# A change to a kernel

A Trainium2 kernel in raw Bass. Each change is traced through the code before it is run; then its result is given, and at the end why.

## The inputs

The reference program's inputs, by name, type and shape:

~~~text
x: float32 [4, 256, 256]
ctx_1024: float32 [4, 256, 128]
g_xattn: float32 [1]
g_ffn: float32 [1]
L0_xattn_in_proj_w: float32 [256, 128]
L0_xattn_conv_w: float32 [256, 4]
L0_xattn_conv_b: float32 [256]
L0_xattn_x_proj_w: float32 [40, 256]
L0_xattn_dt_proj_w: float32 [256, 8]
L0_xattn_dt_proj_b: float32 [256]
L0_xattn_A_log: float32 [256, 16]
L0_xattn_D: float32 [256]
L0_ffn_w_gate: float32 [1024, 256]
L0_ffn_w_up: float32 [1024, 256]
L0_ffn_w_down: float32 [256, 1024]
~~~

## The kernel

This version passes the check below. Parts that the changes do not touch are left out, as marked.

~~~python
import math
from contextlib import ExitStack
import concourse.bass as bass
from concourse import mybir
F32 = mybir.dt.float32
BF16 = mybir.dt.bfloat16
ALU = mybir.AluOpType
ACT = mybir.ActivationFunctionType
AX = mybir.AxisListType
P = 128
B, L, E = 4, 256, 256
DM, DS, DR, DC = 128, 16, 8, 4
I = 1024
HALF = E // P
LC = L // P
NI = I // P
NB = 2
STEPS = DS // NB
DVE_DRIVES = 2
AHEAD = 4
RING = 4
STATES = 3
LN_EPS = 1e-5
Q_EPS = 1e-5
QB = 128.0
# ... lines 26 to 32 stand in the diff
    def begin(self, eng, batch):
        self.eng, self.base, self.count = eng, batch * self.per_batch, 0
        return self
    def __call__(self, ins):
        self.count += 1
        ins.then_inc(self.sem, 1)
        self.eng.wait_ge(self.sem, self.base + self.count)
    def end(self):
        assert self.count == self.per_batch, (self.count, self.per_batch)
def gated_ssm_ffn(nc, x, ctx_1024, g_xattn, g_ffn, in_proj_w, conv_w, conv_b, x_proj_w, dt_proj_w, dt_proj_b,
                  A_log, D, w_gate, w_up, w_down, ident, hadamard, out):
    stack = ExitStack()
    with stack:
        def sb(name, shape, dt=F32):
            return stack.enter_context(nc.sbuf_tensor(name, shape, dt))
        def sem(name):
            return stack.enter_context(nc.semaphore(name))
        xs = sb("xs", [P, B, LC, E])
        ctxs = sb("ctxs", [P, B, LC, DM])
        ctxT = sb("ctxT", [DM, B, L])
        id32 = sb("id32", [P, P])
        id16 = sb("id16", [P, P], BF16)
        had = sb("had", [P, P])
        sel = sb("sel", [3 * 2 * DS, 2 * DS], BF16)
        inw = sb("inw", [P, HALF, DM])
# ... lines 58 to 66 stand in the diff
        dskip = sb("dskip", [P, HALF])
        alog = sb("alog", [P, HALF, DS])
        aneg = sb("aneg", [P, HALF, DS])
# ... lines 70 to 75 left out
        zero_c = sb("zero_c", [P, 1])
        st1 = sb("st1", [P, B * LC, 6])
        mv1 = sb("mv1", [P, B * LC, 2])
# ... lines 79 to 83 left out
        szT = sb("szT", [P, LC, E])
        conv = sb("conv", [P, HALF, L])
        u = sb("u", [P, 3, HALF, L])
# ... lines 87 to 93 stand in the diff
        spr = sb("spr", [P, HALF, L])
        spm = spa
        delta = sb("delta", [P, 2, HALF, L])
        du = sb("du", [P, 2, HALF, L])
        diag = sb("diag", [P, HALF, P])
        Bs = sb("Bs", [P, DVE_DRIVES, NB, L])
# ... lines 100 to 115 left out
        inw0T = xn[:, 0]
# ... lines 117 to 126 left out
        drive = hT.rearrange("p t a c -> p (t a c)").rearrange("p (m h n l) -> p m h n l", m=DVE_DRIVES, h=HALF, n=NB)
# ... lines 128 to 141 left out
        BC, GP, UP = (stack.enter_context(nc.psum_tensor(n, [P, 2 * 512], F32)) for n in ("BC", "GP", "UP"))
        PB, PC = BC[:, 0:512], BC[:, 512:1024]
        PY = stack.enter_context(nc.psum_tensor("PY", [P, 512], F32))
        yg = PY[:].rearrange("p (c e) -> p c e", c=LC)
# ... lines 146 to 152 stand in the diff
        ld_consts, ld_ctx0, ld_inw, ld_taps, ld_small, ld_ctx, ld_x, ld_had, ld_gate = (
# ... lines 154 to 171 stand in the diff
        dve_yg = sem("dve_yg")
        pe_drive, pe_BT, act_BT, pe_duT, act_duT = (
            sem(n) for n in ("pe_drive", "pe_BT", "act_BT", "pe_duT", "act_duT"))
        act_high, act_high0, pool_diag = sem("act_high"), sem("act_high0"), sem("pool_diag")
        dve_r2, act_xn, dve_ainv, act_xr = (sem(n) for n in ("dve_r2", "act_xn", "dve_ainv", "act_xr"))
        dve_stat2, act_r2, dve_q, pe_qT, dve_qT, pe_gate, pe_up, act_sg, dve_mul, act_qT, act_q2T = (
            sem(n) for n in ("dve_stat2", "act_r2", "dve_q", "pe_qT", "dve_qT", "pe_gate", "pe_up", "act_sg", "dve_mul",
                          "act_qT", "act_q2T"))
        pool_fold, pe_tp, act_tp, pe_h, dve_sc, act_tq, dve_q2, pe_q2T, dve_q2T, pe_dn, dve_out = (
            sem(n) for n in ("pool_fold", "pe_tp", "act_tp", "pe_h", "dve_sc", "act_tq", "dve_q2", "pe_q2T", "dve_q2T",
# ... lines 182 to 184 left out
        dve_front_link = Chain(sem("dve_front_link"), 3)
        dve_once = sem("dve_once")
        act_r2_link = Chain(sem("act_r2_link"), 1)
        act_sp_link = Chain(sem("act_sp_link"), 1)
        pool_stage = sem("pool_stage")
        dve_split_link = Chain(sem("dve_split_link"), 1)
        dve_gs, dve_dq = sem("dve_gs"), sem("dve_dq")
        dve_ln_link = Chain(sem("dve_ln_link"), 6)
        dve_sc_link = Chain(sem("dve_sc_link"), 2)
        block = stack.enter_context(nc.Block())
        def front_bank(n):
            return bank4 if n < 2 else X
        def BT_part(n):
            return (X if n == 0 else front_bank(n))[:, L:L + LC * DS]
        def duT_bank(n):
            return bank4 if n == 1 else X
        def dt_bank(n):
            return bank5 if n < 2 else X
        def gateT_bank(k):
            return bank6 if k == 0 else X
        def tokens_bank(f):
            return bank6 if f == 0 else X
# ... lines 207 to 220 left out
        def du_of(n, eng, ops):
            if n >= 2:
                eng.wait_ge(pe_duT, n - 1)
            eng.wait_ge(delta_ready, n + 1)
            ops.tensor_tensor(du[:, n % 2], delta[:, n % 2], u[:, n % 3], ALU.mult).then_inc(du_ready, 1)
        def softplus_tail(n, eng, ops, link, part):
            if part == 0:
                eng.wait_ge(act_sp, n + 1)
                link(ops.tensor_scalar(spm[:], spe[:], 1.0, 1.0, ALU.mult, ALU.add))
                link(ops.tensor_scalar(spm[:], spm[:], 1.0, -1.0, ALU.mult, ALU.add))
# ... lines 231 to 237 stand in the diff
                du_of(n, eng, ops)
                link.end()
        def fold_last(t, eng, ops, cols, done):
            eng.wait_ge(dve_mul, LC * (B - 1) + t + 1)
            for i in range(FOLDS):
# ... lines 243 to 247 left out
                if i + 1 < FOLDS:
                    eng.wait_ge(done, FOLDS * t + i + 1)
        @block.sync
        def _(sp):
            cr = tiles(ctx_1024)
            sp.dma_start(ctxs[:, 0], cr[:, 0:LC]).then_inc(ld_ctx0, 16)
            sp.dma_start(inw[:], in_proj_w.rearrange("(h p) d -> p h d", p=P)).then_inc(ld_inw, 16)
# ... lines 255 to 269 stand in the diff
                         w_down.rearrange("(o p) i -> p o i", p=P)).then_inc(ld_w[2], 16)
            sp.dma_start(had[:], hadamard).then_inc(ld_had, 16)
            for b in range(B):
                for t in range(LC):
                    sp.wait_ge(dve_out, LC * b + t + 1)
                    sp.dma_start(tiles(out)[:, LC * b + t], ot[:, t]).then_inc(stored[t], 16)
            for t in range(LC):
                sp.wait_ge(stored[t], 16 * B)
        @block.tensor
        def _(pe):
            def setup():
# ... lines 281 to 284 left out
                last.then_inc(pe_setup, 1)
                pe.wait_ge(ld_inw, 16)
# ... lines 287 to 315 stand in the diff
                        last = nc.tensor.transpose((PC if at < 512 else PY)[:, at % 512:at % 512 + P], ctxs[:, b, c], id32[:])
                last.then_inc(pe_setup, 1)
            def B_rows(m):
                pe.wait_ge(dve_split, 1)
                pe.wait_ge(act_high0, 1)
# ... lines 321 to 327 stand in the diff
                last.then_inc(pe_B, 1)
            def drive_rows(m, h):
                pe.wait_ge(pool_drive, drives_before(m + 1))
                if m > DVE_DRIVES:
                    pe.wait_ge(dve_scan, HALF * (m - 1) + h + 1)
# ... lines 333 to 339 stand in the diff
                                                   driveT[:, m % RING, c, n, P * h:P * (h + 1)], id32[:])
                last.then_inc(pe_drive, 1)
            def B_T(n):
                for c in range(LC):
                    for h in range(HALF):
                        last = nc.tensor.matmul(BT_part(n)[:, DS * c:DS * (c + 1)], u[:, n % 3, h, P * c:P * (c + 1)],
                                                xpwT[:, h, 0:DS], start=(h == 0), stop=(h == HALF - 1))
                return last
            def du_T(n):
# ... lines 349 to 364 left out
            def C_rows(m):
                b, j = divmod(m, STEPS)
                pe.wait_ge(dve_split, b + 1)
                pe.wait_ge(act_high0, b + 1)
# ... lines 369 to 375 stand in the diff
                last.then_inc(pe_C, 1)
# ... lines 377 to 400 left out
            def in_proj(n, h):
# ... lines 402 to 411 stand in the diff
                    pe.wait_ge(act_szT, n - 1)
                for d in range(DC):
# ... lines 414 to 416 left out
                if h == HALF - 1:
                    last.then_inc(pe_xin, 1)
# ... lines 419 to 439 stand in the diff
                    pe.wait_ge(dve_split, n + 1)
# ... lines 441 to 453 stand in the diff
                    pe.wait_ge(act_duT, B)
                    pe.wait_ge(act_qT, k - 1)
                for h in range(HALF):
                    for c in range(LC):
                        last = nc.tensor.transpose(gateT_bank(k)[:, E * c + P * h:E * c + P * (h + 1)],
                                                   sz[:, h, P * c:P * (c + 1)], id32[:])
                last.then_inc(pe_szT, 1)
# ... lines 461 to 565 left out
            def weight_sum():
                pe.wait_ge(wabs_done, 3)
                pe.wait_ge(act_szT, 1)
                nc.tensor.matmul(bank6[:, 0:3], onesf[:], wsum[:], start=True, stop=True).then_inc(pe_wsum, 1)
            def weight_T(i):
                m, part = divmod(i, 2)
# ... lines 572 to 576 left out
                if i == 1:
                    pe.wait_ge(act_spread, 2)
                bk = (bank6 if i % 2 == 0 else bank5).bitcast(BF16)
                for k in range(8):
                    if m < 2:
                        blk = wq[:, m].rearrange("p (a h c) -> p h a c", a=NI, h=HALF)[:, part, k, :]
                    else:
                        a, oh = 4 * part + k // 2, k % 2
                        blk = wq[:, m].rearrange("p (o a c) -> p o a c", o=HALF, a=NI)[:, oh, a, :]
# ... lines 586 to 604 stand in the diff
                old, new, front = p >= 0, f >= 0, n < B
                for s in range(STEPS):
# ... lines 607 to 616 left out
                    if g + 1 < B * STEPS:
# ... lines 618 to 638 stand in the diff
                            in_proj(n, 0)
# ... lines 640 to 699 left out
        def _(act):
# ... lines 701 to 706 stand in the diff
            def copy_B(m):
                act.wait_ge(pe_B, m + 1)
                nc.scalar.copy(Bs[:, m], PB.rearrange("p (n l) -> p n l", n=NB)).then_inc(act_B, 1)
            def decays(m):
                b, j = divmod(m, STEPS)
                act.wait_ge(delta_ready, b + 1)
                if m >= RING:
                    act.wait_ge(dve_scan, HALF * (m - RING + 1))
                for h in range(HALF):
# ... lines 716 to 722 stand in the diff
                else:
                    act.wait_ge(pe_xdbl, n + 1)
                if n >= 2:
                    act.wait_ge(pool_drive, drives_before(STEPS * (n - 1)))
                nc.scalar.copy(BT[:, n % 2], BT_part(n).rearrange("p (c k) -> p c k", c=LC)).then_inc(act_BT, 1)
            def copy_duT(n):
                act.wait_ge(pe_duT, n + 1)
                if n >= 2:
# ... lines 731 to 744 stand in the diff
                else:
                    act.wait_ge(act_conv, n - 1)
# ... lines 747 to 749 left out
                    nc.scalar.activation(u[:, n % 3], conv[:], ACT.Silu, bias=zero_c[:]).then_inc(act_u, 1)
            def silu_z(n):
# ... lines 752 to 754 left out
                nc.scalar.activation(sz[:], zn[:], ACT.Silu, bias=zero_c[:]).then_inc(act_sz, 1)
            def high_pieces(n):
                act.wait_ge(pe_xdbl, n + 1)
                if n >= 1:
# ... lines 759 to 779 stand in the diff
                act.wait_ge(pe_szT, k + 1)
                if k >= 1:
                    act.wait_ge(dve_x2, k)
                nc.scalar.activation(szT[:], gateT_bank(k).rearrange("p (c e) -> p c e", c=LC), ACT.Copy,
                                     scale=tg[:, 0:1]).then_inc(act_szT, 1)
            def rstd2(f):
                link = act_r2_link.begin(act, f)
# ... lines 787 to 790 left out
            def second_norm(f):
                act.wait_ge(dve_r2, f + 1)
                for c in range(LC):
                    last = nc.scalar.activation(xn[:, c], x2[:, f % 2, c], ACT.Identity, bias=mr2[:, c:c + 1],
                                                scale=rn2[:, c:c + 1])
# ... lines 796 to 825 left out
                nc.scalar.preload_act_table_set("natural_log_exp_and_others")
# ... lines 827 to 880 stand in the diff
                p, f, n = k - 2, k - 1, k + 2
                old, new, front = p >= 0, f >= 0, n < B
                for s in range(STEPS):
                    g = STEPS * k + s
# ... lines 885 to 891 stand in the diff
                            quant_down(p, 0)
# ... lines 893 to 905 left out
                    if s == 5:
                        if old:
# ... lines 908 to 914 stand in the diff
                        decays(g + AHEAD)
                    if s == 0:
                        if 1 <= k < B - 1:
                            softplus(k + 1)
# ... lines 919 to 926 stand in the diff
                    if s == 3:
# ... lines 928 to 960 left out
        def _(pool):
            def drives(m):
                b, j = divmod(m, STEPS)
                pool.wait_ge(act_BT, b + 1)
                pool.wait_ge(act_duT, b + 1)
                if m >= RING + DVE_DRIVES:
                    pool.wait_ge(pe_drive, HALF * drives_before(m - RING + 1))
                for c in range(LC):
                    for n in range(NB):
                        last = nc.gpsimd.tensor_scalar(driveT[:, m % RING, c, n], duT[:, b % 2, c],
                                                       BT[:, b % 2, c, NB * j + n:NB * j + n + 1], 1.0, ALU.mult, ALU.mult)
                last.then_inc(pool_drive, 1)
# ... lines 973 to 992 left out
            def weight_scale(m):
                pool.wait_ge(dve_winv, 1)
# ... lines 995 to 1001 stand in the diff
            nc.gpsimd.memset(onesf[:], 1.0)
            nc.gpsimd.memset(magic_c[:], MAGIC).then_inc(consts, 1)
            for r in range(RING):
                last = nc.gpsimd.memset(decay[:, r, :, :, 0:1], 0.0)
            last.then_inc(decay_zeroed, 1)
            pool.wait_ge(ld_consts, 16)
            pool.wait_ge(ld_conv, 16 * 2)
# ... lines 1009 to 1018 stand in the diff
                for s in range(STEPS):
                    g = STEPS * k + s
# ... lines 1021 to 1028 left out
                    if s == 1:
                        if k == 0:
                            pool_front_link.begin(pool, 0)
                            for part in range(3):
                                softplus_tail(1, pool, nc.gpsimd, pool_front_link, part)
                        if 1 <= k < B - 1:
# ... lines 1035 to 1045 stand in the diff
                    if s == 5:
# ... lines 1047 to 1061 left out
        def _(dve):
            once = [0]
            def link_once(ins):
                once[0] += 1
                ins.then_inc(dve_once, 1)
                dve.wait_ge(dve_once, once[0])
            def newton(link, r, v, tmp):
                link(nc.vector.scalar_tensor_tensor(out=tmp, in0=r, scalar=-0.5, in1=v, op0=ALU.mult, op1=ALU.mult))
# ... lines 1070 to 1078 stand in the diff
                    force = drive_bank(h)
                if g >= STATES:
                    dve.wait_ge(dve_prod, g - STATES + 1)
                nc.vector.tensor_tensor_scan(
# ... lines 1083 to 1114 stand in the diff
                if g >= RING:
                    dve.wait_ge(pe_acc, g - RING + 1)
                nc.vector.tensor_tensor(
                    prod[:, g % RING].rearrange("p h n l -> p h (n l)"),
                    state[:, g % STATES].rearrange("p h n l -> p h (n l)"),
                    PC.unsqueeze(1).to_broadcast([P, HALF, NB * L]), ALU.mult).then_inc(dve_prod, 1)
            def split(n):
                link = dve_split_link.begin(dve, n)
                k = 2 * DS
                dve.wait_ge(act_high, n + 1)
                src = front_bank(n)
                nc.vector.tensor_tensor(bc3[0:2 * k, n], src[0:2 * k, 0:L], high[:], ALU.subtract)
                link(nc.vector.tensor_tensor(rest[k:2 * k], src[k:2 * k, 0:L], high[k:2 * k], ALU.subtract))
                nc.vector.tensor_tensor(bc3[k:2 * k, n], rest[k:2 * k], bc3[k:2 * k, n], ALU.subtract
                                        ).then_inc(dve_split, 1)
                link.end()
# ... lines 1131 to 1187 left out
            def absmax2(f, t):
                link = dve_sc_link.begin(dve, LC * f + t)
# ... lines 1190 to 1210 left out
            def weight_abs(m):
                dve.wait_ge(ld_w[m], 16)
                nc.vector.tensor_reduce(wsum[:, m:m + 1], wnat[:, m], AX.X, ALU.add,
                                        apply_absolute_value=True).then_inc(wabs_done, 1)
            def weight_means():
                dve.wait_ge(pe_wsum, 1)
                dve.wait_ge(act_gate, 1)
                link_once(nc.vector.tensor_scalar(wmean[:], bank6[:, 0:3], 1.0 / (2 * P * I), Q_EPS, ALU.mult, ALU.max))
                nc.vector.tensor_tensor(wdn[:], wmean[:, 2:3], tg[:, 1:2], ALU.mult)
                nc.vector.reciprocal(winv[:], wmean[:]).then_inc(dve_winv, 1)
# ... lines 1221 to 1228 left out
            def first_norm():
                dve.wait_ge(ld_x, 16)
                for i in range(B * LC):
                    last = nc.vector.bn_stats(st1[:, i], xs[:, i // LC, i % LC])
                link_once(last)
                for i in range(B * LC):
# ... lines 1235 to 1243 stand in the diff
                k = slice(2 * DS * i, 2 * DS * (i + 1))
                last = nc.vector.tensor_copy(sel[k, :], id32[k, k])
            last.then_inc(dve_consts, 1)
            dve.wait_ge(pe_setup, 1)
            nc.vector.tensor_copy(ctxT[:, 0], bank4[:, 0:L]).then_inc(dve_setup, 1)
            dve.wait_ge(pe_setup, 2)
            nc.vector.tensor_copy(inw0T, bank5[:, 0:E]).then_inc(dve_setup, 1)
            dve.wait_ge(ld_inw, 16)
            dve.wait_ge(ld_taps, 16)
            for k in range(DC):
                for h in range(HALF):
                    last = nc.vector.tensor_scalar(inwk[:, k, h], inw[:, h], cw[:, h, k:k + 1], None, ALU.mult)
# ... lines 1256 to 1276 stand in the diff
                for s in range(STEPS):
                    g = STEPS * k + s
# ... lines 1279 to 1302 left out
                    if s == 1:
                        if old:
                            absmax2(p, 0)
# ... lines 1306 to 1316 stand in the diff
                        if old:
# ... lines 1318 to 1338 left out
                    if s == 0:
                        if new:
                            residual(f)
# ... lines 1342 to 1347 stand in the diff
            residual(f)
            stats2(f, dve_ln_link.begin(dve, f))
# ... lines 1350 to 1373 left out
def tiles(t):
    return t.rearrange("b l n -> (b l) n").rearrange("(c p) n -> p c n", p=P)
# ... lines 1376 to 1396 left out
~~~

## The check

Each version is built for the chip and then run in the instruction-level simulator with its race detector on. The run must end, and the outputs must be finite and agree with the reference within bounds. A version can fail by a data race, a semaphore race, a deadlock, NaN or inf, wrong values, a read of memory that it has not written, or a refusal by the build. The simulator fills memory that was never written with NaN and refuses most reads of bytes that still belong to an earlier tile. The race detector takes semaphore waits and drains, with what follows from them, as order. Queue order serves between TensorE's matmuls and transposes, except in the row-tile case below; on another engine it does not order a compute instruction's write after an earlier compute instruction's read, whatever the distance. It also counts as data races, when nothing orders them, two engines on one PSUM bank and 32-partition quadrant, reads included; two matmuls from different row tiles of one tiling mode into one bank and quadrant; and two Pool instructions in which different Q7 cores both read or both write the same 16 partitions, the cores being counted from each operand's start partition. A wait on an engine's compute instruction covers its earlier compute instructions. Most reads of SBUF or PSUM bytes last written under another tensor's name are refused, padding included.

## Change 1, to the kernel above

~~~diff
--- before.py
+++ after.py
@@ -26,7 +26,7 @@
 MAGIC = 1.5 * 2.0 ** 23
 FOLDS = NI.bit_length() - 1
 DVE_COLS = 88
-DT0 = 96
+ROWS = 3 * 2 * DS
 class Chain:
     def __init__(self, sem, per_batch):
         self.sem, self.per_batch = sem, per_batch
@@ -58,9 +58,10 @@
         inwk = sb("inwk", [P, DC, HALF, DM])
         inwT = sb("inwT", [DM, DC, E])
         xpw = sb("xpw", [DR + 2 * DS, E])
-        xpwT = sb("xpwT", [P, HALF, DT0 + DR])
-        dtw = sb("dtw", [P, HALF, DT0 + DR])
-        dtwT = sb("dtwT", [DT0 + DR, E])
+        xpwT = sb("xpwT", [P, HALF, ROWS])
+        dtw = sb("dtw", [P, HALF, DR])
+        dtwT = sb("dtwT", [DR, E])
+        dtuT = sb("dtuT", [P, HALF, E])
         cw = sb("cw", [P, HALF, DC])
         cb = sb("cb", [P, HALF])
         dtb = sb("dtb", [P, HALF])
@@ -87,7 +88,6 @@
         bc3 = sb("bc3", [3 * 2 * DS, B, L], BF16)
         high = sb("high", [2 * 2 * DS, L], BF16)
         rest = sb("rest", [2 * 2 * DS, L])
-        dtlo = sb("dtlo", [DT0 + DR, L])
         spa = sb("spa", [P, HALF, L])
         spe = sb("spe", [P, HALF, L])
         spl = sb("spl", [P, HALF, L])
@@ -146,7 +146,7 @@
         X = stack.enter_context(nc.psum_tensor("X", [P, 512], F32))[:]
         bank4, bank5 = GP[:, 0:512], GP[:, 512:1024]
         bank6, bank7 = UP[:, 0:512], UP[:, 512:1024]
-        mean1, ve1, nt1 = (UP[:, 8 * i:8 * (i + 1)] for i in range(3))
+        mean1, ve1, nt1 = (PY[:, 480 + 8 * i:488 + 8 * i] for i in range(3))
         wgT = wT[:, 0].rearrange("p (h i) -> p h i", h=HALF)
         wuT = wT[:, 1].rearrange("p (h i) -> p h i", h=HALF)
         wdT = wT[:, 2].rearrange("p (a o) -> p a o", a=NI)
@@ -154,18 +154,19 @@
             sem(n) for n in ("ld_consts", "ld_ctx0", "ld_inw", "ld_taps", "ld_small", "ld_ctx", "ld_x", "ld_had",
                              "ld_gate"))
         ld_cb, ld_conv, ld_w = sem("ld_cb"), sem("ld_conv"), [sem(f"ld_w{i}") for i in range(3)]
-        zeroed, consts, decay_zeroed = sem("zeroed"), sem("consts"), sem("decay_zeroed")
+        consts, decay_zeroed = sem("consts"), sem("decay_zeroed")
         pe_setup, act_setup, dve_setup = sem("pe_setup"), sem("act_setup"), sem("dve_setup")
         act_gate, dve_aneg, dve_consts = sem("act_gate"), sem("dve_aneg"), sem("dve_consts")
         dve_stat1, act_r1, dve_r1 = sem("dve_stat1"), sem("act_r1"), sem("dve_r1")
         wabs_done, pe_wsum, dve_winv, pool_wt, dve_wq, pe_wT, dve_wT = (
             sem(n) for n in ("wabs_done", "pe_wsum", "dve_winv", "pool_wt", "dve_wq", "pe_wT", "dve_wT"))
         act_tap, dve_conv, dve_drive = sem("act_tap"), sem("dve_conv"), sem("dve_drive")
+        pe_xin0, act_dtw, dve_xpw = sem("pe_xin0"), sem("act_dtw"), sem("dve_xpw")
         dve_fold, pool_fold_last = sem("dve_fold"), sem("pool_fold_last")
         pe_B, act_B, act_decay, pool_drive, dve_scan, pe_C, dve_prod, pe_acc = (
             sem(n) for n in ("pe_B", "act_B", "act_decay", "pool_drive", "dve_scan", "pe_C", "dve_prod", "pe_acc"))
-        pe_xin, dve_inwk, act_conv, act_u, pe_xdbl, dve_split, act_dtlo, pe_draw = (
-            sem(n) for n in ("pe_xin", "dve_inwk", "act_conv", "act_u", "pe_xdbl", "dve_split", "act_dtlo", "pe_draw"))
+        pe_xin, dve_inwk, act_conv, act_u, pe_xdbl, dve_split, pe_draw = (
+            sem(n) for n in ("pe_xin", "dve_inwk", "act_conv", "act_u", "pe_xdbl", "dve_split", "pe_draw"))
         act_spread, act_sp, delta_ready, du_ready, pool_zn, act_sz, pe_szT, act_szT, pe_y, dve_x2 = (
             sem(n) for n in ("act_spread", "act_sp", "delta_ready", "du_ready", "pool_zn", "act_sz", "pe_szT", "act_szT",
                              "pe_y", "dve_x2"))
@@ -231,7 +232,7 @@
                 link(ops.tensor_tensor(spm[:], spm[:], spe[:], ALU.subtract))
             if part == 1:
                 if n >= 2:
-                    eng.wait_ge(act_decay, STEPS * (n - 1))
+                    eng.wait_ge(act_decay, HALF * STEPS * (n - 1))
                 link(ops.tensor_tensor(spl[:], spl[:], spm[:], ALU.subtract))
                 ops.tensor_tensor(delta[:, n % 2], spl[:], spr[:], ALU.add).then_inc(delta_ready, 1)
             if part == 2:
@@ -255,15 +256,13 @@
             with nc.allow_non_contiguous_dma(reason="one value per partition"):
                 sp.dma_start(cb[:], conv_b.rearrange("(h p) -> p h", p=P)).then_inc(ld_cb, 16)
             sp.dma_start(xpw[:], x_proj_w).then_inc(ld_small, 16)
-            sp.wait_ge(zeroed, 1)
-            sp.dma_start(dtw[:, :, DT0:DT0 + DR], dt_proj_w.rearrange("(h p) r -> p h r", p=P)).then_inc(ld_small, 16)
             with nc.allow_non_contiguous_dma(reason="one value per partition"):
                 for dst, src in ((dtb, dt_proj_b), (dskip, D)):
                     sp.dma_start(dst[:], src.rearrange("(h p) -> p h", p=P)).then_inc(ld_conv, 16)
+            sp.dma_start(xs[:].rearrange("p b c d -> p (b c) d"), tiles(x)).then_inc(ld_x, 16)
             sp.dma_start(ctxs[:, 1:B].rearrange("p b c d -> p (b c) d"), cr[:, LC:B * LC]).then_inc(ld_ctx, 16)
             sp.dma_start(wnat[:, 0].rearrange("p (a h) -> p a h", a=NI),
                          w_gate.rearrange("(a p) h -> p a h", p=P)).then_inc(ld_w[0], 16)
-            sp.dma_start(xs[:].rearrange("p b c d -> p (b c) d"), tiles(x)).then_inc(ld_x, 16)
             sp.dma_start(wnat[:, 1].rearrange("p (a h) -> p a h", a=NI),
                          w_up.rearrange("(a p) h -> p a h", p=P)).then_inc(ld_w[1], 16)
             sp.dma_start(wnat[:, 2].rearrange("p (o i) -> p o i", o=HALF),
@@ -287,29 +286,36 @@
                 for h in range(HALF):
                     last = nc.tensor.transpose(bank5[:, P * h:P * (h + 1)], inw[:, h], id32[:])
                 last.then_inc(pe_setup, 1)
-            def setup_weights():
+            def first_in_proj():
+                pe.wait_ge(dve_setup, 2)
+                for h in range(HALF):
+                    nc.tensor.matmul(bank4[:, L * h:L * (h + 1)], inw0T[:, P * h:P * (h + 1)], ctxT[:, 0, :],
+                                     start=True, stop=True).then_inc(pe_xin0, 1)
+            def delta_weights_T():
                 pe.wait_ge(ld_small, 16 * 2)
+                for h in range(HALF):
+                    last = nc.tensor.transpose(PC[0:DR, P * h:P * (h + 1)], dtw[:, h], id32[:])
+                last.then_inc(pe_setup, 1)
+            def delta_weights():
+                pe.wait_ge(act_dtw, 1)
+                for h in range(HALF):
+                    nc.tensor.matmul(PB[:, E * h:E * (h + 1)], xpw[0:DR, P * h:P * (h + 1)], dtwT[:],
+                                     start=True, stop=True).then_inc(pe_setup, 1)
+            def setup_rows():
                 for h in range(HALF):
                     last = nc.tensor.transpose(PY[:, P * h:P * h + DR + 2 * DS], xpw[:, P * h:P * (h + 1)],
                                                id32[0:DR + 2 * DS, 0:DR + 2 * DS])
                 last.then_inc(pe_setup, 1)
-                for h in range(HALF):
-                    last = nc.tensor.transpose(PB[0:DT0 + DR, P * h:P * (h + 1)], dtw[:, h], id32[:])
-                last.then_inc(pe_setup, 1)
-                pe.wait_ge(dve_inwk, 2)
-                for k in range(DC):
+            def setup_taps(part):
+                pe.wait_ge(dve_inwk, part + 1)
+                for k in range(2 * part, 2 * part + 2):
                     for h in range(HALF):
                         last = nc.tensor.transpose(UP[:, E * k + P * h:E * k + P * (h + 1)], inwk[:, k, h], id32[:])
                 last.then_inc(pe_setup, 1)
-            def first_in_proj():
-                pe.wait_ge(dve_setup, 2)
-                for h in range(HALF):
-                    last = nc.tensor.matmul(bank4[:, L * h:L * (h + 1)], inw0T[:, P * h:P * (h + 1)], ctxT[:, 0, :],
-                                            start=True, stop=True)
-                last.then_inc(pe_xin, 1)
             def setup_late():
                 pe.wait_ge(ld_ctx, 16)
-                pe.wait_ge(act_setup, 1)
+                pe.wait_ge(dve_xpw, 1)
+                pe.wait_ge(dve_r1, 1)
                 for b in range(1, B):
                     for c in range(LC):
                         at = (b - 1) * L + P * c
@@ -321,7 +327,7 @@
                 if m >= 1:
                     pe.wait_ge(act_B, m)
                 else:
-                    pe.wait_ge(act_setup, 2)
+                    pe.wait_ge(act_dtw, 1 + HALF)
                 for n in range(NB):
                     last = nc.tensor.matmul(PB[:, L * n:L * (n + 1)], row_pick(NB * m + n), bc3[:, 0, :],
                                             start=True, stop=True)
@@ -333,7 +339,7 @@
                 elif h == 0:
                     pe.wait_ge(act_B, DVE_DRIVES)
                 else:
-                    pe.wait_ge(act_setup, 3)
+                    pe.wait_ge(act_setup, 1)
                 for n in range(NB):
                     for c in range(LC):
                         last = nc.tensor.transpose(drive_bank(h)[:, L * n + P * c:L * n + P * (c + 1)],
@@ -369,7 +375,7 @@
                 if m >= 1:
                     pe.wait_ge(dve_prod, m)
                 else:
-                    pe.wait_ge(act_setup, 4)
+                    pe.wait_ge(act_setup, 2)
                 for n in range(NB):
                     last = nc.tensor.matmul(PC[:, L * n:L * (n + 1)], row_pick(DS + NB * j + n), bc3[:, b, :],
                                             start=True, stop=True)
@@ -402,10 +408,9 @@
                 if h > 0:
                     pass
                 elif n == 1:
-                    pe.wait_ge(act_setup, 4)
+                    pe.wait_ge(act_setup, 2)
                     pe.wait_ge(dve_split, n)
                     pe.wait_ge(act_high0, n)
-                    pe.wait_ge(act_dtlo, n)
                 elif n == 2:
                     pe.wait_ge(act_duT, 1)
                 else:
@@ -419,21 +424,21 @@
             def x_dbl(n):
                 pe.wait_ge(act_u, n + 1)
                 if n == 0:
-                    pe.wait_ge(act_setup, 1)
+                    pe.wait_ge(dve_xpw, 1)
                 if n >= 2:
                     pe.wait_ge(act_conv, n - 1)
                 if n == 3:
                     pe.wait_ge(act_duT, n)
                 for h in range(HALF):
-                    last = nc.tensor.matmul(front_bank(n)[0:DT0 + DR, 0:L], xpwT[:, h, :], u[:, n % 3, h, :],
+                    last = nc.tensor.matmul(front_bank(n)[0:ROWS, 0:L], xpwT[:, h, :], u[:, n % 3, h, :],
                                             start=(h == 0), stop=(h == HALF - 1))
                 if n >= 1:
                     last = B_T(n)
                 last.then_inc(pe_xdbl, 1)
-            def dt_proj(n):
-                pe.wait_ge(act_dtlo, n + 1)
+            def delta_raw(n):
+                pe.wait_ge(act_u, n + 1)
                 if n == 0:
-                    pe.wait_ge(act_setup, 2)
+                    pe.wait_ge(act_dtw, 1 + HALF)
                 elif n == 1:
                     pe.wait_ge(act_spread, 1)
                 else:
@@ -441,13 +446,14 @@
                     pe.wait_ge(act_high0, n + 1)
                     pe.wait_ge(act_BT, n + 1)
                 for h in range(HALF):
-                    last = nc.tensor.matmul(dt_bank(n)[:, L * h:L * (h + 1)], dtwT[DT0:DT0 + DR, P * h:P * (h + 1)],
-                                            dtlo[DT0:DT0 + DR, :], start=True, stop=True)
-                last.then_inc(pe_draw, 1)
+                    for i in range(HALF):
+                        last = nc.tensor.matmul(dt_bank(n)[:, L * h:L * (h + 1)], dtuT[:, i, P * h:P * (h + 1)],
+                                                u[:, n % 3, i, :], start=(i == 0), stop=(i == HALF - 1))
+                    last.then_inc(pe_draw, 1)
             def gate_T(k):
                 pe.wait_ge(act_sz, k + 1)
                 if k == 0:
-                    pe.wait_ge(act_setup, 3)
+                    pe.wait_ge(act_setup, 1)
                 elif k + 1 < B:
                     pe.wait_ge(act_spread, k + 2)
                 else:
@@ -586,19 +592,23 @@
                     last = nc.tensor.transpose(bk[:, P * k:P * (k + 1)], blk, id16[:])
                 last.then_inc(pe_wT, 1)
             setup()
+            delta_weights_T()
             first_in_proj()
-            setup_weights()
+            delta_weights()
+            setup_rows()
             pe.wait_ge(dve_consts, 1)
+            delta_raw(0)
             x_dbl(0)
-            dt_proj(0)
+            B_T(0).then_inc(pe_BT, 1)
+            setup_taps(0)
             B_rows(0)
-            B_T(0).then_inc(pe_BT, 1)
+            setup_taps(1)
+            B_rows(1)
+            du_T(0)
             setup_late()
-            B_rows(1)
+            C_rows(0)
             in_proj(1, 0)
-            du_T(0)
             in_proj(1, 1)
-            C_rows(0)
             x_dbl(1)
             for k in range(B):
                 p, f, n = k - 2, k - 1, k + 2
@@ -618,21 +628,17 @@
                         C_rows(g + 1)
                     accumulate(g)
                     if s == 0:
-                        if k == 0:
-                            dt_proj(1)
-                            gate_T(0)
-                        if 1 <= k < B - 1:
-                            dt_proj(k + 1)
+                        if k < B - 1:
+                            delta_raw(k + 1)
                         if old:
                             hadamard_mm(p, 0)
                     if s == 1:
-                        if k == 0:
-                            weight_sum()
-                        if k >= 1:
-                            gate_T(k)
+                        gate_T(k)
                         if old:
                             inter_T(p, 1)
                     if s == 2:
+                        if k == 0:
+                            weight_sum()
                         if old:
                             q2_T(p, 0)
                         if front:
@@ -701,6 +707,7 @@
             def setup_loads():
                 act.dma_start(id32[:], ident).then_inc(ld_consts, 16)
                 act.dma_start(cw[:], conv_w.rearrange("(h p) k -> p h k", p=P)).then_inc(ld_taps, 16)
+                act.dma_start(dtw[:], dt_proj_w.rearrange("(h p) r -> p h r", p=P)).then_inc(ld_small, 16)
                 act.dma_start(gates[:, 0:1], g_xattn.partition_broadcast(P)).then_inc(ld_gate, 16)
                 act.dma_start(gates[:, 1:2], g_ffn.partition_broadcast(P)).then_inc(ld_gate, 16)
                 act.dma_start(alog[:], A_log.rearrange("(h p) n -> p h n", p=P)).then_inc(ld_gate, 16)
@@ -716,7 +723,7 @@
                     for n in range(NB):
                         last = nc.scalar.activation(decay[:, m % RING, h, n, 1:L], delta[:, b % 2, h, 1:L], ACT.Exp,
                                                     bias=zero_c[:], scale=aneg[:, h, NB * j + n:NB * j + n + 1])
-                last.then_inc(act_decay, 1)
+                    last.then_inc(act_decay, 1)
             def copy_BT(n):
                 if n == 0:
                     act.wait_ge(pe_BT, 1)
@@ -731,14 +738,14 @@
                     act.wait_ge(pool_drive, drives_before(STEPS * (n - 1)))
                 nc.scalar.copy(duT[:, n % 2], duT_bank(n).rearrange("p (c e) -> p c e", c=LC)).then_inc(act_duT, 1)
             def conv_out(n):
-                act.wait_ge(pe_xin, n + 1)
+                act.wait_ge(pe_xin, n)
                 act.wait_ge(act_u, n)
                 for h in range(HALF):
                     last = nc.scalar.activation(conv[:, h, :], X[:, L * h:L * (h + 1)], ACT.Identity, bias=cb[:, h:h + 1])
                 last.then_inc(act_conv, 1)
             def silu_u(n):
                 if n == 1:
-                    act.wait_ge(pe_xin, n + 1)
+                    act.wait_ge(pe_xin, n)
                     for h in range(HALF):
                         last = nc.scalar.activation(u[:, n, h], bank4[:, L * h:L * (h + 1)], ACT.Silu, bias=cb[:, h:h + 1])
                     last.then_inc(act_u, 1)
@@ -759,21 +766,20 @@
                     act.wait_ge(dve_split, n)
                 nc.scalar.copy(high[:], front_bank(n)[0:2 * 2 * DS, 0:L]).then_inc(act_high, 1)
                 nc.scalar.copy(bc3[4 * DS:6 * DS, n], front_bank(n)[4 * DS:6 * DS, 0:L]).then_inc(act_high0, 1)
-            def dt_rows(n):
-                act.wait_ge(pe_xdbl, n + 1)
-                nc.scalar.copy(dtlo[DT0:DT0 + DR, :], front_bank(n)[DT0:DT0 + DR, 0:L]).then_inc(act_dtlo, 1)
             def softplus(n):
                 link = act_sp_link.begin(act, n)
-                act.wait_ge(pe_draw, n + 1)
                 if n >= 1:
                     act.wait_ge(delta_ready, n)
                 for h in range(HALF):
+                    act.wait_ge(pe_draw, HALF * n + h + 1)
                     v = dt_bank(n)[:, L * h:L * (h + 1)]
                     nc.scalar.activation(spr[:, h], v, ACT.Relu, bias=dtb[:, h:h + 1])
                     last = nc.scalar.activation(spa[:, h], v, ACT.Abs, bias=dtb[:, h:h + 1])
                 last.then_inc(act_spread, 1)
                 act.wait_ge(act_spread, n + 1)
                 link(nc.scalar.activation(spe[:], spa[:], ACT.Exp, bias=zero_c[:], scale=-1.0))
+                if n == 0:
+                    high_pieces(0)
                 nc.scalar.activation(spl[:], spe[:], ACT.Ln, bias=one_c[:]).then_inc(act_sp, 1)
                 link.end()
             def gate_out(k):
@@ -827,54 +833,49 @@
             setup_loads()
             for_silu()
             act.wait_ge(consts, 1)
+            act.wait_ge(pe_setup, 3)
+            nc.scalar.copy(dtwT[:], PC[0:DR, 0:E]).then_inc(act_dtw, 1)
             act.wait_ge(ld_taps, 16)
             act.wait_ge(ld_cb, 16)
-            act.wait_ge(pe_xin, 1)
             for h in range(HALF):
-                last = nc.scalar.activation(conv[:, h], bank4[:, L * h:L * (h + 1)], ACT.Identity, bias=cb[:, h:h + 1],
-                                            scale=cw[:, h, DC - 1:DC])
-            last.then_inc(act_tap, 1)
-            act.wait_ge(pe_setup, 3)
-            xp = PY[:, 0:HALF * P].rearrange("p (h k) -> p h k", h=HALF)
-            nc.scalar.copy(xpwT[:, :, 0:DT0].rearrange("p h (i k) -> p h i k", i=3),
-                           xp[:, :, DR:DR + 2 * DS].unsqueeze(2).to_broadcast([P, HALF, 3, 2 * DS]))
-            nc.scalar.copy(xpwT[:, :, DT0:DT0 + DR], xp[:, :, 0:DR]).then_inc(act_setup, 1)
-            act.wait_ge(pe_setup, 4)
-            nc.scalar.copy(dtwT[DT0:DT0 + DR, :], PB[DT0:DT0 + DR, 0:E]).then_inc(act_setup, 1)
+                act.wait_ge(pe_xin0, h + 1)
+                nc.scalar.activation(conv[:, h], bank4[:, L * h:L * (h + 1)], ACT.Identity, bias=cb[:, h:h + 1],
+                                     scale=cw[:, h, DC - 1:DC]).then_inc(act_tap, 1)
             act.wait_ge(ld_gate, 16 * 3)
             nc.scalar.activation(tg[:], gates[:], ACT.Tanh, bias=zero_c[:]).then_inc(act_gate, 1)
-            act.wait_ge(dve_conv, 2 * (DC - 1))
-            nc.scalar.activation(u[:, 0], conv[:], ACT.Silu, bias=zero_c[:]).then_inc(act_u, 1)
+            for h in range(HALF):
+                act.wait_ge(pe_setup, 4 + h)
+                nc.scalar.copy(dtuT[:, h], PB[:, E * h:E * (h + 1)]).then_inc(act_dtw, 1)
+                act.wait_ge(dve_conv, (DC - 1) * (h + 1))
+                last = nc.scalar.activation(u[:, 0, h], conv[:, h], ACT.Silu, bias=zero_c[:])
+            last.then_inc(act_u, 1)
             for_exp()
+            act.wait_ge(ld_conv, 16 * 2)
+            softplus(0)
             nc.scalar.activation(aneg[:], alog[:], ACT.Exp, bias=zero_c[:]).then_inc(act_gate, 1)
-            dt_rows(0)
-            high_pieces(0)
-            act.wait_ge(ld_conv, 16 * 2)
-            act.wait_ge(pe_setup, 5)
-            nc.scalar.copy(inwT[:].rearrange("p k e -> p (k e)"), UP[:]).then_inc(act_setup, 1)
-            softplus(0)
+            copy_BT(0)
             copy_B(0)
-            copy_BT(0)
-            act.wait_ge(pe_setup, 6)
-            nc.scalar.copy(ctxT[:, 1:3], PC.rearrange("p (b l) -> p b l", b=2))
-            nc.scalar.copy(ctxT[:, 3], PY[:, 0:L]).then_inc(act_setup, 1)
-            act.wait_ge(dve_stat1, 1)
+            act.wait_ge(dve_aneg, 1)
+            act.wait_ge(decay_zeroed, 1)
+            decays(0)
+            act.wait_ge(dve_stat1, 2)
             nc.scalar.activation(ln1[:], mv1[:, :, 1], ACT.Ln, bias=eps_c[:]).then_inc(act_r1, 1)
             act.wait_ge(act_r1, 1)
             nc.scalar.activation(r1[:], ln1[:], ACT.Exp, bias=zero_c[:], scale=-0.5).then_inc(act_r1, 1)
-            act.wait_ge(dve_aneg, 1)
-            act.wait_ge(decay_zeroed, 1)
-            decays(0)
             copy_B(1)
             copy_duT(0)
+            act.wait_ge(pe_setup, 8)
+            nc.scalar.copy(inwT[:].rearrange("p k e -> p (k e)"), UP[:]).then_inc(act_setup, 1)
             decays(1)
+            act.wait_ge(pe_setup, 9)
+            nc.scalar.copy(ctxT[:, 1:3], PC.rearrange("p (b l) -> p b l", b=2))
+            nc.scalar.copy(ctxT[:, 3], PY[:, 0:L]).then_inc(act_setup, 1)
             decays(2)
+            decays(3)
             for_silu()
             silu_u(1)
             silu_z(0)
             for_exp()
-            decays(3)
-            dt_rows(1)
             copy_BT(1)
             high_pieces(1)
             for k in range(B):
@@ -885,7 +886,6 @@
                     if s == 1:
                         if k == 0:
                             softplus(1)
-                            gate_out(0)
                         if new:
                             rstd2(f)
                         if old:
@@ -908,7 +908,6 @@
                             q2_out_early(p, 1)
                     if s == 7:
                         if front:
-                            dt_rows(n)
                             copy_BT(n)
                             high_pieces(n)
                     if g + AHEAD < B * STEPS:
@@ -919,8 +918,7 @@
                     if s == 1:
                         if old:
                             inter_out(p, 1)
-                        if k >= 1:
-                            gate_out(k)
+                        gate_out(k)
                     if s == 2:
                         if old:
                             q2_out_early(p, 0)
@@ -995,7 +993,6 @@
                 pool.wait_ge(ld_w[m], 16)
                 nc.gpsimd.tensor_scalar(wnat[:, m], wnat[:, m], winv[:, m:m + 1], MAGIC, ALU.mult, ALU.add
                                         ).then_inc(pool_wt, 1)
-            nc.gpsimd.memset(dtw[:], 0.0).then_inc(zeroed, 1)
             nc.gpsimd.memset(zero_c[:], 0.0)
             nc.gpsimd.memset(one_c[:], 1.0)
             nc.gpsimd.memset(eps_c[:], LN_EPS)
@@ -1009,10 +1006,9 @@
             for h in range(HALF):
                 last = nc.gpsimd.tensor_scalar(diag[:, h], id32[:], dskip[:, h:h + 1], 1.0, ALU.mult, ALU.mult)
             last.then_inc(pool_diag, 1)
-            drives(DVE_DRIVES)
+            for m in range(DVE_DRIVES, AHEAD):
+                drives(m)
             norm_z(0)
-            for m in range(DVE_DRIVES + 1, AHEAD):
-                drives(m)
             for k in range(B):
                 p, f, n = k - 2, k - 1, k + 2
                 old, new, front = p >= 0, f >= 0, n < B
@@ -1035,11 +1031,12 @@
                             pool_front_link.begin(pool, k)
                             softplus_tail(k + 1, pool, nc.gpsimd, pool_front_link, 0)
                     if s == 2:
-                        if k == 0:
-                            weight_scale(0)
                         if k + 1 < B:
                             norm_z(k + 1)
                     if s == 3:
+                        if k == 0:
+                            weight_scale(0)
+                    if s == 4:
                         if k == 0:
                             weight_scale(1)
                             weight_scale(2)
@@ -1070,9 +1067,9 @@
                 link(nc.vector.tensor_tensor(tmp, tmp, r, ALU.mult))
                 return nc.vector.scalar_tensor_tensor(out=r, in0=tmp, scalar=1.5, in1=r, op0=ALU.add, op1=ALU.mult)
             def scan(g, h):
-                dve.wait_ge(act_decay, g + 1)
+                dve.wait_ge(act_decay, HALF * g + h + 1)
                 if g < DVE_DRIVES:
-                    dve.wait_ge(dve_drive, g + 1)
+                    dve.wait_ge(dve_drive, HALF * g + h + 1)
                     force = drive[:, g, h].rearrange("p n l -> p (n l)")
                 else:
                     dve.wait_ge(pe_drive, HALF * drives_before(g) + h + 1)
@@ -1083,32 +1080,34 @@
                     state[:, g % STATES, h].rearrange("p n l -> p (n l)"), decay[:, g % RING, h].rearrange("p n l -> p (n l)"),
                     force, 0.0, ALU.mult, ALU.add).then_inc(dve_scan, 1)
             def first_conv():
-                for d in range(1, DC):
-                    for h in range(HALF):
+                for h in range(HALF):
+                    for d in range(1, DC):
                         if d == 1:
-                            dve.wait_ge(act_tap, 1)
+                            dve.wait_ge(act_tap, h + 1)
                         else:
-                            dve.wait_ge(dve_conv, HALF * (d - 2) + h + 1)
+                            dve.wait_ge(dve_conv, (DC - 1) * h + d - 1)
                         nc.vector.scalar_tensor_tensor(out=conv[:, h, d:L], in0=bank4[:, L * h:L * (h + 1) - d],
                                                        scalar=cw[:, h, DC - 1 - d:DC - d], in1=conv[:, h, d:L],
                                                        op0=ALU.mult, op1=ALU.add).then_inc(dve_conv, 1)
-            def delta_on_vector(n):
-                link = dve_front_link.begin(dve, n)
-                dve.wait_ge(act_sp, n + 1)
+            def first_delta():
+                link = dve_front_link.begin(dve, 0)
+                dve.wait_ge(act_sp_link.sem, 1)
                 link(nc.vector.tensor_scalar(spm[:], spe[:], 1.0, None, ALU.add))
                 link(nc.vector.scalar_tensor_tensor(out=spm[:], in0=spm[:], scalar=-1.0, in1=spe[:],
                                                     op0=ALU.add, op1=ALU.subtract))
+                split(0)
+                dve.wait_ge(act_sp, 1)
                 link(nc.vector.tensor_tensor(spl[:], spl[:], spm[:], ALU.subtract))
-                nc.vector.tensor_tensor(delta[:, n], spl[:], spr[:], ALU.add).then_inc(delta_ready, 1)
-                du_of(n, dve, nc.vector)
+                nc.vector.tensor_tensor(delta[:, 0], spl[:], spr[:], ALU.add).then_inc(delta_ready, 1)
+                dve.wait_ge(act_gate, 2)
+                nc.vector.tensor_scalar(aneg[:], aneg[:], -1.0, None, ALU.mult).then_inc(dve_aneg, 1)
+                du_of(0, dve, nc.vector)
                 link.end()
-            def first_drive(m):
+            def first_drive(m, h):
                 dve.wait_ge(act_B, m + 1)
                 dve.wait_ge(du_ready, 1)
-                for h in range(HALF):
-                    last = nc.vector.tensor_tensor(drive[:, m, h], du[:, 0, h, :].unsqueeze(1).to_broadcast([P, NB, L]),
-                                                   Bs[:, m], ALU.mult)
-                last.then_inc(dve_drive, 1)
+                nc.vector.tensor_tensor(drive[:, m, h], du[:, 0, h, :].unsqueeze(1).to_broadcast([P, NB, L]),
+                                        Bs[:, m], ALU.mult).then_inc(dve_drive, 1)
             def times_C(g):
                 dve.wait_ge(dve_scan, HALF * (g + 1))
                 dve.wait_ge(pe_C, g + 1)
@@ -1235,9 +1234,8 @@
                     last = nc.vector.bn_aggr(mv1[:, i], st1[:, i])
                 last.then_inc(dve_stat1, 1)
                 dve.wait_ge(dve_stat1, 1)
-                dve.wait_ge(act_setup, 3)
                 nc.vector.tensor_copy(mean1, mv1[:, :, 0])
-                link_once(nc.vector.tensor_scalar(ve1, mv1[:, :, 1], LN_EPS, None, ALU.add))
+                nc.vector.tensor_scalar(ve1, mv1[:, :, 1], LN_EPS, None, ALU.add).then_inc(dve_stat1, 1)
             dve.wait_ge(ld_consts, 16)
             nc.vector.tensor_copy(id16[:], id32[:])
             for i in range(3):
@@ -1256,21 +1254,23 @@
                 if k % 2 == 1:
                     last.then_inc(dve_inwk, 1)
             first_conv()
-            weight_abs(0)
-            split(0)
-            dve.wait_ge(act_gate, 2)
-            nc.vector.tensor_scalar(aneg[:], aneg[:], -1.0, None, ALU.mult).then_inc(dve_aneg, 1)
+            dve.wait_ge(pe_setup, 6)
+            xp = PY[:, 0:HALF * P].rearrange("p (h k) -> p h k", h=HALF)
+            nc.vector.tensor_copy(xpwT[:].rearrange("p h (i k) -> p h i k", i=3),
+                                  xp[:, :, DR:DR + 2 * DS].unsqueeze(2).to_broadcast([P, HALF, 3, 2 * DS])
+                                  ).then_inc(dve_xpw, 1)
             first_norm()
-            delta_on_vector(0)
-            first_drive(0)
-            scan(0, 0)
-            scan(0, 1)
-            first_drive(1)
+            first_delta()
+            for h in range(HALF):
+                first_drive(0, h)
+                scan(0, h)
+            for h in range(HALF):
+                first_drive(1, h)
             dve.wait_ge(act_r1, 2)
             link_once(newton(link_once, r1[:], ve1, nt1))
             nc.vector.scalar_tensor_tensor(out=mr1[:], in0=mean1, scalar=-1.0, in1=r1[:],
                                            op0=ALU.mult, op1=ALU.mult).then_inc(dve_r1, 1)
-            weight_abs(1)
+            weight_abs(0)
             for k in range(B):
                 p, f, n = k - 2, k - 1, k + 2
                 old, new, front = p >= 0, f >= 0, n < B
@@ -1306,11 +1306,11 @@
                         if new:
                             second_rstd(f, dve_ln_link)
                     if s == 2:
-                        if k == 0:
-                            weight_means()
                         if new:
                             token_scale(f, dve_ln_link)
                     if s == 3:
+                        if k == 0:
+                            weight_means()
                         if old:
                             absmax2(p, 1)
                     if s == 4:
@@ -1342,6 +1342,9 @@
                             stats2(f, dve_ln_link.begin(dve, f))
                         if 1 <= k < B - 1:
                             split(k + 1)
+                        if k == 0:
+                            weight_abs(1)
+                    if s == 1:
                         if k == 0:
                             weight_abs(2)
             p, f = B - 2, B - 1
~~~

### Trace

1. Hunks.
- `DT0` goes, `ROWS`=96; `xpwT`, `dtw`, `dtwT` shrink; `dtuT` is new; `dtlo`, `zeroed`, `act_dtlo` go.
- `mean1, ve1, nt1` move from UP to `PY[:, 480:504]`.
- New semaphores `pe_xin0`, `act_dtw`, `dve_xpw`.
- `act_decay`, `dve_drive`, `act_tap`, `pe_draw` count per half.
- Loads: `xs` earlier, `dtw` on the ACT queue.
- PE setup is split into `delta_weights_T` (PC), `delta_weights` (PB), `setup_rows` (PY), `setup_taps` (UP); `delta_raw` replaces `dt_proj`; `act_setup` waits renumbered; prologue reordered; `gate_T`, `weight_sum` move.
- ACT: `pe_xin` waits drop by one; `high_pieces(0)` inside `softplus`; prologue reordered.
- Pool: `drives`, `norm_z`, `weight_scale` move.
- DVE: `first_conv` reordered, `first_delta`, `xpwT` copy, `weight_abs` and `weight_means` move.

2. Counts. `pe_setup`: 1, 2 from `setup`; 3 `delta_weights_T`; 4, 5 `delta_weights`; 6 `setup_rows`; 7, 8 `setup_taps`; 9 `setup_late`. ACT waits 3 (`dtwT`), 4+h (`dtuT`), 8 (`inwT`), 9 (`ctxT`); DVE waits 6 (`xpwT`). All match. `act_setup`: 1 `inwT`, 2 `ctxT`; old 3 and 4 became 1 and 2. `act_dtw`: 1, then 2 and 3; `delta_raw(0)` and `B_rows(0)` wait 3. `ld_small` reaches 32 only with both `xpw` and `dtw` landed. `pe_xin` now starts at `in_proj(1)`, hence wait n. `act_decay`: `scan(0,0)` 1, `scan(31,1)` 64 = 2·32; `softplus_tail(2)` waits 16 = 2·8. `pe_draw`: `softplus(3)`, h=1 waits 8. `dve_conv`: h=0 gives 1..3, h=1 gives 4..6; ACT waits 3 and 6. Any other waiters on `act_decay` in left-out lines cannot be checked.

3. Do `dtuT` copies collide in PB? PB is one bank, columns 0:512. PE writes h=0 into 0:256 and increments `pe_setup` to 4, then writes h=1 into 256:512, with no wait between:
`nc.tensor.matmul(PB[:, E * h:E * (h + 1)], xpw[0:DR, ...], dtwT[:], ...).then_inc(pe_setup, 1)`.
ACT, h=0: `act.wait_ge(pe_setup, 4 + h)`, then `nc.scalar.copy(dtuT[:, h], PB[:, E * h:E * (h + 1)])` over all 128 partitions. The wait for 4 covers only the first matmul. Could an earlier ACT wait cover the second? The earlier ones are `pe_setup` 3, `ld_taps`, `ld_cb`, `pe_xin0` 1 and 2, `ld_gate`. `first_in_proj` precedes `delta_weights` on PE, so `pe_xin0` 2 says nothing about it. In the other direction, the h=1 matmul waits only on `act_dtw` 1, which precedes the copy. So the ACT read of PB 0:256 and the PE write of PB 256:512 are unordered on one bank and all four quadrants. The Trainium skill, page "PSUM — Partial Sum Buffer", states that two engines on one bank and quadrant collide even at disjoint columns, and the check counts this as a data race.

4. An earlier instance in bank4. `first_in_proj` writes `bank4[:, 0:256]` (`pe_xin0` 1), then `bank4[:, 256:512]` (2), no wait between. ACT h=0 waits `pe_xin0` ≥ 1 and reads `bank4[:, 0:256]`. Its prior wait `pe_setup` 3 belongs to `delta_weights_T`, issued before `first_in_proj`. The old code waited `pe_xin` 1, set by the last matmul. Now ACT's h=0 read is unordered with PE's h=1 write in bank4, GP columns 0:512, a single bank.

5. ACT against DVE in bank4. `first_conv` h=0, d=1 waits `act_tap` ≥ 1 and reads `bank4[:, 0:255]`. ACT's h=1 activation reads `bank4[:, 256:512]` and gives `act_tap` 2; it waits only on `pe_xin0` 2. In the old code `act_tap` 1 came after both ACT reads. Is DVE ordered some other way? Its earlier waits are `ld_consts`, `pe_setup` 1 and 2, `ld_inw`, `ld_taps`; none reaches ACT's h=1 read. Reads against reads on one bank and quadrant are counted, so this pair is unordered too. The same DVE read is also unordered with PE's h=1 matmul, since `act_tap` 1 implies only `pe_xin0` 1.

6. Is the bank count right? `GP` is `[P, 2 * 512]` F32, 4 KiB per partition; `bank4 = GP[:, 0:512]` is 2 KiB, one bank. `L * h` offsets 0 and 256 both fall inside it. BC, GP, UP take two banks each, PY and X one: eight banks. The halves share a bank.

7. `softplus` repeats the pattern. n=0: `delta_raw(0)` writes bank5 0:256 (`pe_draw` 1), then 256:512 (2). ACT h=0 waits `pe_draw` ≥ 1 and reads bank5 0:256 while the h=1 group is unordered with it. For n=2, 3 the bank is X, with waits 5 and 7.

8. Operands. `delta_weights_T` transposes `dtw[:, h]` (128×8) into `PC[0:8, 128h:...]`; start partition 0. `delta_weights` has K=8 from partition 0 for both operands, M=128, N=256. The product is xpw[r, i]·dtw[e, r] summed over r, so `dtuT[:, i, 128h:...]` times `u[:, n%3, i]` equals the old two-stage projection up to rounding. `dtw` is fully written by its DMA, so the memset is not needed. The `xpwT` copy has one PSUM input and writes all 96 columns; `B_T` still reads 0:16, the B rows. `dtuT` adds 2 KiB, `dtlo` frees 1 KiB, `dtw` frees 768 bytes.

9. PY with the norm scratch. `setup_rows` writes PY (6); DVE waits 6, reads it, then `first_norm` writes 480:496, columns the copy does not read. `setup_late` writes `PY[:, 0:256]` after `dve_r1` 1, which follows the last DVE use of `mean1`. `newton` reads `ve1` after `act_r1` 2, which follows `dve_stat1` 2. ACT's PY read follows `pe_setup` 9. This closes on `pe.wait_ge(dve_r1, 1)`.

10. Cycles in the prologue? PE `B_rows(0)` needs `dve_split` 1; `split(0)` needs `act_high` 1, from `high_pieces(0)` in `softplus(0)`, needing `pe_xdbl` 1, issued earlier. `setup_late` needs `dve_r1`, which needs `act_r1` 2, after `decays(0)`, needing `dve_aneg` and `delta_ready` from `first_delta`; `copy_B(0)` needs `B_rows(0)`. DVE `first_drive(1)` needs `copy_B(1)`, after the `r1` activations, needing `B_rows(1)`, before `setup_late`. No cycle shows. In the loop, `weight_sum` at s=2 needs `weight_abs(2)` at s=1 and `gate_out(0)` at s=1; the surrounding lines are partly left out.

11. Chains: `first_delta` links three times, matching `Chain(..., 3)`. Its wait on `act_sp_link.sem` 1 covers the Exp that wrote `spe` and read `spa`, which `spm` aliases.

12. Weighing. Counts, values and liveness hold on the printed lines. The per-half signalling leaves two engines unordered on one PSUM bank in three places, whatever the schedule, because no wait or drain orders the pairs. First met should be bank4 in the prologue (steps 4 and 5), then PB (step 3), then bank5 (step 7). The forecast is a data race as a PSUM bank conflict.

Verdict before the run: it fails with a data race (chance of passing: 6 in 100).

### Result

The version failed with a data race.

~~~text
PsumBankConflict: PSUM bank conflict (core 0): Activation READ(GP) and the earlier PE WRITE(GP) both use PSUM bank 2, partitions 0-31, and nothing orders them: the earlier instruction is PE instruction #8 and engine Activation is only synchronized with PE instructions through #7.
Prior Instruction I-96 :  PE Matmult out=[dt.float32@GP_set+256:[[1024, 128], [1, 256]]] in=[dt.float32@ctxT_set:[[1024, 128], [1, 256]], dt.float32@xn_set+128:[[512, 128], [1, 128]]] start_tensor_calc=True stop_tensor_calc=True tile_size=(128, 128) tile_position=(0, 0)  update:S[pe_xin0]++1
Current Instruction I-1609 : ACT Activation wait:S[pe_xin0]>=1 out=[dt.float32@conv_set:[[512, 128], [1, 256]]] in=[dt.float32@GP_set:[[1024, 128], [1, 256]], dt.float32@cb_set:[[2, 128], [1, 1]], dt.float32@cw_set+3:[[8, 128], [1, 1]], 0] func=ActivationFunctionType.Identity  update:S[act_tap]++1
~~~

## Trying a fix

Step 4 found this. The earlier `PE WRITE(GP)` at GP+256 is the h=1 matmul of `first_in_proj`; `Activation READ(GP)` waits only `pe_xin0` 1. The reads must follow the whole bank's writes. Steps 3, 5 and 7 name the same slip in PB, `act_tap` and `pe_draw`; all are mended.

~~~diff
--- before.py
+++ after.py
@@ -772,5 +772,5 @@
                     act.wait_ge(delta_ready, n)
                 for h in range(HALF):
-                    act.wait_ge(pe_draw, HALF * n + h + 1)
+                    act.wait_ge(pe_draw, HALF * (n + 1))
                     v = dt_bank(n)[:, L * h:L * (h + 1)]
                     nc.scalar.activation(spr[:, h], v, ACT.Relu, bias=dtb[:, h:h + 1])
@@ -839,5 +839,5 @@
             act.wait_ge(ld_cb, 16)
             for h in range(HALF):
-                act.wait_ge(pe_xin0, h + 1)
+                act.wait_ge(pe_xin0, HALF)
                 nc.scalar.activation(conv[:, h], bank4[:, L * h:L * (h + 1)], ACT.Identity, bias=cb[:, h:h + 1],
                                      scale=cw[:, h, DC - 1:DC]).then_inc(act_tap, 1)
@@ -845,5 +845,5 @@
             nc.scalar.activation(tg[:], gates[:], ACT.Tanh, bias=zero_c[:]).then_inc(act_gate, 1)
             for h in range(HALF):
-                act.wait_ge(pe_setup, 4 + h)
+                act.wait_ge(pe_setup, 3 + HALF)
                 nc.scalar.copy(dtuT[:, h], PB[:, E * h:E * (h + 1)]).then_inc(act_dtw, 1)
                 act.wait_ge(dve_conv, (DC - 1) * (h + 1))
@@ -1084,5 +1084,5 @@
                     for d in range(1, DC):
                         if d == 1:
-                            dve.wait_ge(act_tap, h + 1)
+                            dve.wait_ge(act_tap, HALF)
                         else:
                             dve.wait_ge(dve_conv, (DC - 1) * h + d - 1)
~~~

Each first read of a shared bank now follows its last write: `pe_xin0` 2, `pe_setup` 5, `pe_draw` 2(n + 1). DVE starts after both ACT reads of bank4, at `act_tap` 2. The counts are reached by increments that need none of the delayed readers, so no cycle arises, and no space is added. The risk left is a further fault that this one hid, in the reordered prologue or in left-out waits. Chance of passing: 80 in 100.

The patched version passed the check.

The run confirms that the four waits together order these PSUM accesses; no wait was tested alone, and nothing ran on a chip. The patch cures the fault and gives up the first half's overlap with the second; separate banks could keep it. "The reads must follow the whole bank's writes" is too strict: PE's second write could instead wait for the first half's read. "need none of the delayed readers" is false: `pe_draw` 2 needs `act_dtw` 3, from the delayed copies, and `act_tap` 2 comes from delayed reads. Neither closes a cycle.

## Why change 1 failed

The rule comes from the Trainium skill, page "PSUM — Partial Sum Buffer": two engines on one bank and quadrant collide even at disjoint columns. The original kernel incremented `pe_xin` once, on the `last` matmul, which covered both halves; `act_tap` 1 likewise followed both ACT reads.

By that page a chip would be harmed when the accesses overlap: it raises `PSUM_COLLISION`, and colliding reads mostly return wrong data (not run).

The trace in hindsight. Step 4 decided it, and step 12 ranked bank4 first. The further pairs, steps 3, 5 and 7, were never reported by a run of their own: the failing run stopped at the first. The patched version orders them all, for every n in `softplus`, n=1 included, which step 7 does not spell out. Step 12's "three places" is one short: it names bank4, PB and bank5 and leaves out X, where step 7 had the same fault for n=2 and 3. Step 3's list of ACT's earlier waits omits `consts`, which does not order the pair. Step 10's loop ordering rested on left-out lines; the failing run stopped before testing it, and the patched version, which leaves it as it was, passed.

To carry over. When one increment after a group of matmuls becomes one increment per half, check whether the halves share a 2 KiB PSUM bank and a 32-partition quadrant. If they do, the first half's reader is unordered with the second half's write unless another wait orders the two, in either direction. Reads by two engines need the same order.
